# A change to a kernel

A Trainium2 kernel in raw Bass. Each change is traced through the code before it is run; then its result is given, and at the end why.

## The inputs

From the reference program:

~~~python
kernel_name = 'mk_decoder_preln_d4_seqx_r8_3357f6'
~~~

The reference program's inputs, by name, type and shape:

~~~text
x: float32 [8, 128, 128]
ctx_1024: float32 [8, 128, 128]
mask_BxSxS2_bf0: bool [8, 128, 128]
L0_attn_Wq: float32 [128, 1024]
L0_attn_Wkv: float32 [128, 64]
L0_attn_null_kv: float32 [64]
L0_attn_Wout: float32 [1024, 128]
L0_xattn_Wk: float32 [128, 128]
L0_xattn_bk: float32 [128]
L0_xattn_Wq: float32 [128, 128]
L0_xattn_bq: float32 [128]
L0_xattn_Wv: float32 [128, 128]
L0_xattn_bv: float32 [128]
L0_xattn_W1: float32 [128, 512]
L0_xattn_b1: float32 [512]
L0_xattn_W2: float32 [512, 128]
L0_xattn_b2: float32 [128]
L0_ffn_w_gate: float32 [512, 128]
L0_ffn_w_up: float32 [512, 128]
L0_ffn_w_down: float32 [128, 512]
L1_attn_in_proj_w: float32 [644, 128]
L1_attn_conv_w: float32 [384, 4]
L1_attn_conv_b: float32 [384]
L1_attn_init_states: float32 [4, 64, 64]
L1_attn_dt_bias: float32 [4]
L1_attn_A_log: float32 [4]
L1_attn_D: float32 [4]
L1_attn_norm_w: float32 [256]
L1_attn_out_proj_w: float32 [128, 256]
L1_xattn_wq_w: float32 [128, 128]
L1_xattn_wq_b: float32 [128]
L1_xattn_wk_w: float32 [128, 128]
L1_xattn_wk_b: float32 [128]
L1_xattn_wv_w: float32 [128, 128]
L1_xattn_wv_b: float32 [128]
L1_xattn_wo_w: float32 [128, 128]
L1_xattn_wo_b: float32 [128]
L1_ffn_router_scale: float32 [128]
L1_ffn_router_w: float32 [128, 8]
L1_ffn_gating_w: float32 [8, 2, 256, 128]
L1_ffn_linear_w: float32 [8, 256, 128]
L1_ffn_per_expert_scale: float32 [8]
L2_attn_Wq: float32 [128, 768]
L2_attn_Wk: float32 [128, 768]
L2_attn_Wv: float32 [128, 1536]
L2_attn_Wg: float32 [128, 1536]
L2_attn_Wo: float32 [1536, 128]
L2_attn_conv_q: float32 [768, 4]
L2_attn_conv_k: float32 [768, 4]
L2_attn_conv_v: float32 [1536, 4]
L2_attn_Wgk: float32 [128, 12]
L2_attn_Wb: float32 [128, 12]
L2_attn_b_b: float32 [12]
L2_attn_A_log: float32 [12]
L2_attn_dt_bias: float32 [12]
L2_attn_g_norm_weight: float32 [128]
L2_xattn_w_q: float32 [128, 128]
L2_xattn_b_q: float32 [128]
L2_xattn_w_k: float32 [128, 128]
L2_xattn_b_k: float32 [128]
L2_xattn_w_v: float32 [128, 128]
L2_xattn_b_v: float32 [128]
L2_xattn_w_o: float32 [128, 128]
L2_xattn_b_o: float32 [128]
L2_ffn_router_w: float32 [64, 128]
L2_ffn_correction_bias: float32 [64]
L2_ffn_up_w: float32 [64, 128, 64]
L2_ffn_down_w: float32 [64, 64, 128]
L2_ffn_shared_up_w: float32 [128, 256]
L2_ffn_shared_down_w: float32 [256, 128]
L3_attn_w_r: float32 [128, 128]
L3_attn_w_k: float32 [128, 128]
L3_attn_w_v: float32 [128, 128]
L3_attn_w_g: float32 [128, 128]
L3_attn_w_o: float32 [128, 128]
L3_attn_time_maa_k: float32 [128]
L3_attn_time_maa_v: float32 [128]
L3_attn_time_maa_r: float32 [128]
L3_attn_time_maa_g: float32 [128]
L3_attn_time_decay: float32 [16]
L3_attn_time_faaaa: float32 [16]
L3_attn_ln_g: float32 [128]
L3_attn_ln_b: float32 [128]
L3_xattn_Wq: float32 [128, 128]
L3_xattn_Wk: float32 [128, 128]
L3_xattn_Wv: float32 [128, 128]
L3_xattn_Wo: float32 [128, 128]
L3_ffn_W1: float32 [8, 128, 512]
L3_ffn_b1: float32 [8, 512]
L3_ffn_W2: float32 [8, 512, 128]
L3_ffn_b2: float32 [8, 128]
L3_ffn_Wr: float32 [128, 8]
L3_ffn_br: float32 [8]
~~~

## The kernel

This version passes the check below. Parts that the changes do not touch are left out, as marked.

~~~python
import numpy as np
import concourse.bass as bass
from concourse import mybir
F32 = mybir.dt.float32
BF16 = mybir.dt.bfloat16
U8 = mybir.dt.uint8
ALU = mybir.AluOpType
ACT = mybir.ActivationFunctionType
X = mybir.AxisListType.X
B, T, D = 8, 128, 128
H, HD = 16, 8
TOK = B * T
# ... lines 13 to 48 left out
class Pack:
    def __init__(self, tile, places, loaded):
        self.tile, self.places, self.loaded = tile, places, loaded
# ... lines 52 to 63 left out
def layer_norm(nc, g, st, loads, awaited):
    norm = Norm(nc, g, st)
    with nc.Block() as block:
        @block.sync
        def _(sp):
            start_loads(sp, loads, awaited)
        @block.vector
        def _(dve):
            for half in range(2):
                norm.center(dve, half)
            for half in range(2):
                norm.variance(dve, half)
            for half in range(2):
                norm.scale(dve, half)
        @block.gpsimd
        def _(pool):
            norm.set_power(pool)
            for half in range(2):
                norm.invert(pool, half)
        @block.tensor
        def _(pe):
            for half in range(2):
                norm.turn(pe, half, g.bank[half])
        @block.scalar
        def _(act):
            for half in range(2):
                norm.square(act, half)
            for half in range(2):
                norm.keep(act, half, g.bank[half])
def start_loads(sp, loads, awaited):
    for pack, source in loads:
        sp.dma_start(pack.tile, source).then_inc(pack.loaded, 16)
    for pack in awaited:
        sp.wait_ge(pack.loaded, 16)
def turn_context(nc, g, loads):
    with Stage(nc, "context") as st:
        ctx = st.sb("ctx", [T, B, D])
        loaded, turned = st.sem("loaded"), st.sem("turned")
        with nc.Block() as block:
            @block.sync
            def _(sp):
                sp.dma_start(g.const.tile, g.dram["const"]).then_inc(g.const.loaded, 16)
                sp.dma_start(g.x[:], g.dram["x"].rearrange("b t d -> t b d")).then_inc(g.x_loaded, 16)
                sp.dma_start(ctx[:], g.dram["ctx_1024"].rearrange("b t d -> t b d")).then_inc(loaded, 16)
                for pack, source in loads:
                    sp.dma_start(pack.tile, source).then_inc(pack.loaded, 16)
                sp.dma_start(g.mask8[:], g.dram["mask"].rearrange("b q k -> q b k")).then_inc(g.mask_loaded, 16)
            @block.tensor
            def _(pe):
                pe.wait_ge(g.const.loaded, 16)
                pe.wait_ge(loaded, 16)
                for half in range(2):
                    for j in range(4):
                        last = nc.tensor.transpose(g.bank[half][:, j * T:(j + 1) * T], ctx[:, 4 * half + j, :], g.ident)
                    last.then_inc(turned, 1)
            @block.scalar
            def _(act):
                for half in range(2):
                    act.wait_ge(turned, half + 1)
                    nc.scalar.activation(g.ctxT[:, half * HALF:(half + 1) * HALF], g.bank[half][:], ACT.Copy)
            @block.vector
            def _(dve):
                dve.wait_ge(g.const.loaded, 16)
                dve.wait_ge(g.x_loaded, 16)
                nc.vector.tensor_copy(g.ident_bf[:], g.ident)
                nc.vector.tensor_copy(g.causal_bf[:, 0, :], g.const["neg_causal"])
                nc.vector.tensor_copy(g.shifted_bf[:, 0, :], g.const["neg_shifted"])
                nc.vector.tensor_reduce(g.in_group[:], g.const["head"].rearrange("p (i r) -> p r i", r=4), X, ALU.add)
            @block.gpsimd
            def _(pool):
                nc.gpsimd.memset(g.ones_slots[:], 0.0)
                pool.drain()
                for s in range(4):
                    nc.gpsimd.memset(g.ones_slots[:, s, s * HD:(s + 1) * HD], 1.0)
def multi_query_attention(nc, g, w, st):
    NH, DH, Q = 16, 64, 4
# ... lines 140 to 153 left out
        st.sem(s) for s in ("proj", "kept_even", "kept_odd", "kv_made", "null_made", "null_kept"))
# ... lines 155 to 157 left out
        st.sem(s) for s in names)
    bank = g.bank
    with nc.Block() as block:
        @block.gpsimd
        def _(pool):
            nc.gpsimd.memset(kv[:, :, DH:DH + 1], 1.0)
        @block.tensor
        def _(pe):
            pe.wait_ge(w.loaded, 16)
# ... lines 167 to 187 left out
        def _(act):
            for m in range(0, 2 * (NH // 2 + 1), 2):
                act.wait_ge(proj, m + 1)
                dst = qT[:, m // 2, :] if m // 2 < NH // 2 else kvT[:]
                nc.scalar.activation(dst[:, 0:HALF], bank[m % 6][:], ACT.Copy).then_inc(kept_even, 1)
        @block.vector
        def _(dve):
            for m in range(1, 2 * (NH // 2 + 1), 2):
                dve.wait_ge(proj, m + 1)
                dst = qT[:, m // 2, :] if m // 2 < NH // 2 else kvT[:]
                nc.vector.tensor_copy(dst[:, HALF:TOK], bank[m % 6][:]).then_inc(kept_odd, 1)
            dve.wait_ge(kv_made, 1)
            nc.vector.tensor_copy(kv[:, :, 0:DH], rows_of(bank[6][:], B))
            dve.wait_ge(null_made, 1)
            nc.vector.tensor_copy(null_q[:], bank[7][:, 0:NH]).then_inc(null_kept, 1)
            dve.wait_ge(null_made, 2)
            nc.vector.tensor_copy(null_score[:], rows_of(bank[7][:, 0:B * NH], B))
# ... lines 205 to 208 left out
    with nc.Block() as block:
        @block.gpsimd
        def _(pool):
            def stage(n, u):
# ... lines 213 to 216 left out
            def step(i, r):
                if has_unit(i, r, -2, PER) and (r + 2) % UN == 0:
                    m, n, u, q, e = unit_of(i, r + 2)
                    stage(n, u)
# ... lines 221 to 227 left out
            stage(0, 0)
# ... lines 229 to 280 left out
        def _(act):
            def stage(n, u):
# ... lines 283 to 285 left out
            def step(i, r):
                if has_unit(i, r, -2, PER) and (r + 2) % UN == 0:
                    m, n, u, q, e = unit_of(i, r + 2)
                    stage(n, u)
# ... lines 290 to 294 left out
                if has_unit(i, r, 0, PER):
                    m, n, u, q, e = unit_of(i, r)
                    act.wait_ge(centered, done(m))
                    nc.scalar.activation(p[:, e, :], p[:, e, :], ACT.Exp, scale=SCALE).then_inc(exped, 1)
# ... lines 299 to 304 left out
            stage(0, 0)
# ... lines 306 to 341 left out
class Norm:
    def __init__(self, nc, g, st):
        self.nc, self.g = nc, g
        (self.centered, self.squared, self.var_ready, self.rstd_ready, self.h_ready, self.turned, self.hT_kept,
         self.power_set) = (st.sem("norm_" + s) for s in ("centered", "squared", "var_ready", "rstd_ready", "h_ready",
                                                          "turned", "hT_kept", "power_set"))
        self.total, self.mean, self.sq, self.sumsq, self.var, self.rstd, self.power = g.norm_scratch
    def center(self, dve, half):
        nc, g, b = self.nc, self.g, slice(4 * half, 4 * half + 4)
        nc.vector.tensor_reduce(self.total[:, b], g.x[:, b, :], X, ALU.add)
        dve.drain()
        nc.vector.tensor_scalar(self.mean[:, b], self.total[:, b], 1.0 / D, None, ALU.mult)
        dve.drain()
        nc.vector.tensor_tensor(g.h[:, b, :], g.x[:, b, :], bc(self.mean[:, b], 2, D),
                                ALU.subtract).then_inc(self.centered, 1)
    def square(self, act, half):
        b = slice(4 * half, 4 * half + 4)
        act.wait_ge(self.centered, half + 1)
        self.nc.scalar.activation(self.sq[:, b, :], self.g.h[:, b, :], ACT.Square).then_inc(self.squared, 1)
    def variance(self, dve, half, eps=1e-5):
        nc, b = self.nc, slice(4 * half, 4 * half + 4)
        dve.wait_ge(self.squared, half + 1)
        nc.vector.tensor_reduce(self.sumsq[:, b], self.sq[:, b, :], X, ALU.add)
        dve.drain()
        nc.vector.tensor_scalar(self.var[:, b], self.sumsq[:, b], 1.0 / D, eps, ALU.mult, ALU.add).then_inc(self.var_ready, 1)
    def set_power(self, pool):
        self.nc.gpsimd.memset(self.power[:], -0.5).then_inc(self.power_set, 1)
    def invert(self, pool, half):
        b = slice(4 * half, 4 * half + 4)
        pool.wait_ge(self.power_set, 1)
        pool.wait_ge(self.var_ready, half + 1)
        self.nc.gpsimd.tensor_tensor(self.rstd[:, b], self.var[:, b], self.power[:, b], ALU.pow).then_inc(self.rstd_ready, 1)
    def scale(self, dve, half):
        nc, g, b = self.nc, self.g, slice(4 * half, 4 * half + 4)
        dve.wait_ge(self.rstd_ready, half + 1)
        nc.vector.tensor_tensor(g.h[:, b, :], g.h[:, b, :], bc(self.rstd[:, b], 2, D), ALU.mult).then_inc(self.h_ready, 1)
    def turn(self, pe, half, bank):
        pe.wait_ge(self.h_ready, half + 1)
        for j in range(4):
            last = self.nc.tensor.transpose(bank[:, j * T:(j + 1) * T], self.g.h[:, 4 * half + j, :], self.g.ident)
        last.then_inc(self.turned, 1)
    def keep(self, act, half, bank):
        act.wait_ge(self.turned, half + 1)
        self.nc.scalar.activation(self.g.hT[:, half * HALF:(half + 1) * HALF], bank[:], ACT.Copy).then_inc(self.hT_kept, 1)
def small_head_attention(nc, g, w, st, scale, keys_from, mask=None, mask_source=None, out_weight=None):
    PAIRS = 2 * B
    norm = Norm(nc, g, st)
# ... lines 389 to 397 left out
        st.sem(s) for s in ("cleared", "shift_ready", "mask_ready", "q_made", "q_kept", "k_made", "k_kept", "k_kept_too",
                            "kT_kept", "v_made", "v_kept", "biased", "scored", "centered", "exped", "turned", "pT_kept",
                            "mixed", "raw_kept", "sums_turned", "inverted", "widened", "spread", "normed", "projected",
                            "added"))
    bank = g.bank
# ... lines 403 to 411 left out
    with nc.Block() as block:
        @block.sync
        def _(sp):
            start_loads(sp, st.loads, [])
        @block.gpsimd
        def _(pool):
            norm.set_power(pool)
# ... lines 419 to 421 left out
            pool.wait_ge(w.loaded, 16)
# ... lines 423 to 426 left out
            norm.invert(pool, 0)
            norm.invert(pool, 1)
# ... lines 429 to 442 left out
        def _(pe):
# ... lines 444 to 452 left out
            def make_queries(half):
                pe.wait_ge(norm.hT_kept, half + 1)
# ... lines 455 to 477 left out
            def turn(P):
# ... lines 479 to 514 left out
            pe.wait_ge(w.loaded, 16)
# ... lines 516 to 518 left out
            norm.turn(pe, 0, hT_bank[0])
# ... lines 520 to 524 left out
            norm.turn(pe, 1, hT_bank[1])
# ... lines 526 to 528 left out
            for P in range(PAIRS + 4):
# ... lines 530 to 538 left out
                if P < PAIRS:
                    turn(P)
# ... lines 541 to 543 left out
        def _(act):
            def keep_keys():
                act.wait_ge(shift_ready, 1)
                act.wait_ge(k_made, 1)
                for r in range(4):
                    nc.scalar.activation(ks[:, r, 0:HALF], k_bank[0][:], ACT.Identity, bias=shift[:, r:r + 1],
                                         scale=g.in_group[:, r:r + 1]).then_inc(k_kept, 1)
# ... lines 551 to 558 left out
            def weigh(P):
                for m in (2 * P, 2 * P + 1):
                    act.wait_ge(centered, m + 1)
                    nc.scalar.activation(p[:, m % 4, :], p[:, m % 4, :], ACT.Exp, scale=scale).then_inc(exped, 1)
            def keep(P):
                n = P // 2
                if P % 2 == 0 and n >= 2:
                    act.wait_ge(mixed, n - 1)
                for e in range(2):
                    act.wait_ge(turned, 2 * P + e + 1)
                    nc.scalar.activation(pT[:, n % 2, 2 * (P % 2) + e, :], tps[e][:], ACT.Copy).then_inc(pT_kept, 1)
# ... lines 570 to 574 left out
            norm.square(act, 0)
            norm.square(act, 1)
            if not keys_here:
                keep_keys()
            norm.keep(act, 0, hT_bank[0])
# ... lines 580 to 583 left out
            norm.keep(act, 1, hT_bank[1])
# ... lines 585 to 587 left out
            for P in range(PAIRS + 1):
                if P < PAIRS:
                    weigh(P)
# ... lines 591 to 594 left out
                if P < PAIRS:
                    keep(P)
        @block.vector
        def _(dve):
            def center(P):
# ... lines 600 to 609 left out
            def invert(n):
                dve.wait_ge(sums_turned, n + 1)
                if n >= 2:
                    dve.wait_ge(widened, n - 1)
                nc.vector.reciprocal(inv[:, n % 2, :], rows_of(mix_part(n, TURNED), H)[:, :, 0]).then_inc(inverted, 1)
# ... lines 615 to 623 left out
            norm.center(dve, 0)
            norm.center(dve, 1)
            norm.variance(dve, 0)
            norm.variance(dve, 1)
            norm.scale(dve, 0)
            norm.scale(dve, 1)
            for P in range(PAIRS + 4):
                n = P // 2
                if P < PAIRS:
                    center(P)
                if P % 2 == 1 and n - 2 >= 0 and out_weight is not None:
                    add(n - 2)
                if P % 2 == 1 and 1 <= n <= B:
                    invert(n - 1)
# ... lines 638 to 640 left out
def cross_attention(nc, g, w, st):
    small_head_attention(nc, g, w, st, HD ** -0.5, g.ctxT, out_weight=w["wo"])
def masked_cross_attention(nc, g, w, st):
    mask = st.sb("mask", [T, B, T], BF16)
    small_head_attention(nc, g, w, st, HD ** -0.5, g.ctxT, lambda n: mask[:, n, :], (mask, g.mask8), out_weight=w["wo"])
def attention_with_mlp(nc, g, w, st):
    NJ = 4
    bank = g.bank
# ... lines 649 to 669 left out
        def _(act):
            for m in range(2 * NJ):
                j, half = m % NJ, m // NJ
                act.wait_ge(up, m + 1)
                nc.scalar.activation(hid[:, j, half * HALF:(half + 1) * HALF], bank[m % 6][:], ACT.Gelu,
                                     bias=w["b1"][:, j:j + 1]).then_inc(kept, 1)
        @block.vector
        def _(dve):
            nc.vector.tensor_tensor(g.x[:], g.x[:], bc(w["b2"], 1, B), ALU.add)
            dve.drain()
            for half in range(2):
                b = slice(4 * half, 4 * half + 4)
                dve.wait_ge(down, half + 1)
                nc.vector.tensor_tensor(g.x[:, b, :], g.x[:, b, :], rows_of(bank[6 + half][:], 4), ALU.add)
class SoftmaxRouter:
    E = 8
    def __init__(self, nc, g, w, st):
        self.nc, self.g, self.w = nc, g, w
        E = self.E
        self.combine = st.sb("combine", [T, B, E])
        self.logit, self.best, self.keep = st.sb("logit", [T, B, E]), st.sb("best", [T, B, 8]), st.sb("keep", [T, B, E])
        self.total, self.combT = st.sb("total", [T, B]), st.sb("combT", [E, TOK])
# ... lines 692 to 695 left out
    def tensor(self, pe):
        nc, g, w = self.nc, self.g, self.w
        for b in range(B):
            last = nc.tensor.matmul(g.bank[7][:, b * self.E:(b + 1) * self.E], g.hT[:, b * T:(b + 1) * T], w["router"],
                                    start=True, stop=True)
        last.then_inc(self.made, 1)
    def turn_weights(self, pe):
        nc, g = self.nc, self.g
        pe.wait_ge(self.routed, 1)
        for b in range(B):
            last = nc.tensor.transpose(g.bank[6 + b // 4][0:self.E, (b % 4) * T:(b % 4 + 1) * T], self.combine[:, b, :],
# ... lines 707 to 715 left out
    def scalar(self, act):
        act.wait_ge(self.centered, 1)
        self.nc.scalar.activation(self.logit[:], self.logit[:], ACT.Exp).then_inc(self.exped, 1)
    def keep_weights(self, act):
        act.wait_ge(self.combine_turned, 1)
        for half in range(2):
            last = self.nc.scalar.activation(self.combT[:, half * HALF:(half + 1) * HALF],
                                             self.g.bank[6 + half][0:self.E, :], ACT.Copy)
        last.then_inc(self.combT_kept, 1)
    def vector(self, dve):
        nc, g, w, E = self.nc, self.g, self.w, self.E
        logit, best, keep, total = self.logit, self.best, self.keep, self.total
        dve.wait_ge(self.made, 1)
        nc.vector.tensor_tensor(logit[:], rows_of(g.bank[7][:, 0:B * E], B), bc(w["br"], 1, B), ALU.add)
        dve.drain()
        for b in range(B):
            nc.vector.max(best[:, b, :], logit[:, b, :])
        dve.drain()
        nc.vector.tensor_tensor(keep[:], logit[:], best[:, :, 1:2].to_broadcast([T, B, E]), ALU.is_ge)
        dve.drain()
        nc.vector.tensor_tensor(logit[:], logit[:], best[:, :, 0:1].to_broadcast([T, B, E]),
                                ALU.subtract).then_inc(self.centered, 1)
        dve.wait_ge(self.exped, 1)
        nc.vector.tensor_tensor(keep[:], keep[:], logit[:], ALU.mult)
        dve.drain()
        nc.vector.tensor_reduce(total[:], keep[:], X, ALU.add)
        dve.drain()
        nc.vector.reciprocal(total[:], total[:])
        dve.drain()
        nc.vector.tensor_tensor(self.combine[:], keep[:], bc(total[:], 2, E), ALU.mult).then_inc(self.routed, 1)
# ... lines 746 to 750 left out
class RenormedRouter:
    E = 8
    def __init__(self, nc, g, w, st):
        self.nc, self.g, self.w = nc, g, w
        E = self.E
        self.combine = st.sb("combine", [T, B, E])
        self.sq, self.meansq, self.rms = st.sb("sq", [T, B, D]), st.sb("meansq", [T, B]), st.sb("rms", [T, B])
        self.power, self.router = st.sb("power", [T, B]), st.sb("router", [D, E])
        self.logit, self.best, self.keep = st.sb("logit", [T, B, E]), st.sb("best", [T, B, 8]), st.sb("keep", [T, B, E])
        self.total, self.fix = st.sb("total", [T, B]), st.sb("fix", [T, B])
        self.power_set, self.squared, self.rms_ready, self.router_ready, self.made, self.centered, self.exped = (
            st.sem(s) for s in ("power_set", "squared", "rms_ready", "router_ready", "made", "centered", "exped"))
    def gpsimd(self, pool):
        nc = self.nc
        nc.gpsimd.memset(self.power[:], -0.5).then_inc(self.power_set, 1)
        pool.wait_ge(self.power_set, 1)
        pool.wait_ge(self.squared, 1)
        nc.gpsimd.tensor_tensor(self.rms[:], self.meansq[:], self.power[:], ALU.pow).then_inc(self.rms_ready, 1)
    def tensor(self, pe):
        nc, g = self.nc, self.g
        pe.wait_ge(self.router_ready, 1)
        for b in range(B):
            last = nc.tensor.matmul(g.bank[7][:, b * self.E:(b + 1) * self.E], g.hT[:, b * T:(b + 1) * T], self.router[:],
                                    start=True, stop=True)
        last.then_inc(self.made, 1)
# ... lines 776 to 785 stand in the diff
        dve.drain()
# ... lines 787 to 792 stand in the diff
        dve.drain()
        for b in range(B):
            nc.vector.max(best[:, b, :], logit[:, b, :])
        dve.drain()
        nc.vector.tensor_tensor(keep[:], logit[:], best[:, :, 1:2].to_broadcast([T, B, E]), ALU.is_ge)
        dve.drain()
        nc.vector.tensor_tensor(logit[:], logit[:], best[:, :, 0:1].to_broadcast([T, B, E]),
                                ALU.subtract).then_inc(self.centered, 1)
        dve.wait_ge(self.exped, 1)
        nc.vector.tensor_tensor(keep[:], keep[:], logit[:], ALU.mult)
        dve.drain()
        nc.vector.tensor_reduce(total[:], keep[:], X, ALU.add)
        dve.drain()
        nc.vector.tensor_scalar(fix[:], total[:], 0.0, None, ALU.is_le)
        dve.drain()
        nc.vector.tensor_tensor(total[:], total[:], fix[:], ALU.add)
        dve.drain()
        nc.vector.reciprocal(total[:], total[:])
        dve.drain()
        nc.vector.tensor_tensor(keep[:], keep[:], bc(total[:], 2, E), ALU.mult)
        dve.drain()
        nc.vector.tensor_tensor(self.combine[:], keep[:], bc(w["expert_scale"], 1, B), ALU.mult)
def route_grouped_top8(nc, g, w, st, combine):
    E, G = 64, 8
    bank = g.bank
    score, biased, chosen = st.sb("score", [T, B, E]), st.sb("biased", [T, B, E]), st.sb("chosen", [T, B, E])
    rest = st.sb("rest", [T, B, E])
    top1, top2, count = st.sb("top1", [T, B * G]), st.sb("top2", [T, B * G]), st.sb("count", [T, B * G])
    gsum, gbest, gkeep = st.sb("gsum", [T, B, G]), st.sb("gbest", [T, B, 8]), st.sb("gkeep", [T, B * G])
    best, total = st.sb("best", [T, B, 8]), st.sb("total", [T, B])
    made, sigmoid_ready = st.sem("made"), st.sem("sigmoid_ready")
    groups = lambda t: t[:].rearrange("p b (g e) -> p (b g) e", e=G)
    with nc.Block() as block:
        @block.tensor
        def _(pe):
            pe.wait_ge(w.loaded, 16)
            for b in range(B):
                last = nc.tensor.matmul(bank[0][:, b * E:(b + 1) * E], g.hT[:, b * T:(b + 1) * T], w["router"],
                                        start=True, stop=True)
            last.then_inc(made, 1)
        @block.scalar
        def _(act):
            act.wait_ge(made, 1)
            nc.scalar.activation(score[:], rows_of(bank[0][:], B), ACT.Sigmoid).then_inc(sigmoid_ready, 1)
        @block.vector
        def _(dve):
# ... lines 839 to 864 left out
            for b in range(B):
                nc.vector.max(best[:, b, :], biased[:, b, :])
            dve.drain()
            for b in range(B):
                nc.vector.match_replace(rest[:, b, :], best[:, b, :], biased[:, b, :], NEG)
# ... lines 870 to 874 left out
            nc.vector.tensor_reduce(total[:], chosen[:], X, ALU.add)
            dve.drain()
            nc.vector.tensor_scalar(total[:], total[:], 1e-20, None, ALU.add)
            dve.drain()
            nc.vector.reciprocal(total[:], total[:])
            dve.drain()
            nc.vector.tensor_scalar(total[:], total[:], 2.5, None, ALU.mult)
            dve.drain()
            nc.vector.tensor_tensor(combine[:, :, 0:E], chosen[:], bc(total[:], 2, E), ALU.mult)
def squared_experts(nc, g, w, st, combine, widths):
    UN = len(widths)
    bank = g.bank
# ... lines 887 to 890 left out
        st.sem(s) for s in ("staged", "hidden", "part", "weighed", "scaled", "turned", "aT_kept", "summed", "added"))
# ... lines 892 to 981 left out
            credit(dve, scaled, added)
            pipeline(dve, step, PER, LAG)
def many_experts(nc, g, w, st):
    combine = st.sb("combine", [T, B, 68])
    with nc.Block() as block:
        @block.gpsimd
        def _(pool):
            nc.gpsimd.memset(combine[:, :, 64:68], 1.0)
    route_grouped_top8(nc, g, w, st, combine)
# ... lines 991 to 997 stand in the diff
    up, out = bank[0:4], bank[4:6]
    UNITS = 2 * E
# ... lines 1000 to 1007 stand in the diff
            def project_up(m):
                half, ex, u = unit(m)
                for j in range(2 * TILES):
                    if m >= 1:
                        freed = activated if j < TILES else gated
                        pe.wait_ge(freed, TILES * (m - 1) + j % TILES + 1)
                    at = (2 * TILES * ex + j) * 128
                    nc.tensor.matmul(up[j][:], w["up"][:, at:at + 128], g.hT[:, half * HALF:(half + 1) * HALF],
                                     start=True, stop=True).then_inc(hidden, 1)
            def project_down(m):
                half, ex, u = unit(m)
                pe.wait_ge(gated, TILES * (m + 1))
                if m >= 2:
                    pe.wait_ge(added, m - 1)
                for b in range(4):
                    for j in range(TILES):
                        at = (TILES * ex + j) * D
# ... lines 1025 to 1041 stand in the diff
                        act.wait_ge(gated, TILES * (m - 2) + j + 1)
                    nc.scalar.activation(act_out[:, u, j, :], up[j][:], ACT.Gelu_apprx_tanh).then_inc(activated, 1)
        @block.vector
        def _(dve):
            def gate(m):
                half, ex, u = unit(m)
                if m >= 2:
                    dve.wait_ge(summed, m - 1)
                for j in range(TILES):
                    dve.wait_ge(activated, TILES * m + j + 1)
                    dve.wait_ge(hidden, 2 * TILES * m + TILES + j + 1)
                    nc.vector.tensor_tensor(aT[:, u, j, :], up[TILES + j][:], act_out[:, u, j, :],
                                            ALU.mult).then_inc(gated, 1)
            def weigh(m):
                half, ex, u = unit(m)
                dve.wait_ge(summed, m + 1)
                dve.drain()
                for b in range(4):
                    seq = 4 * half + b
                    last = nc.vector.scalar_tensor_tensor(g.x[:, seq, :], out[u][:, b * D:(b + 1) * D],
# ... lines 1062 to 1076 stand in the diff
    rows_loaded, rows_turned, shift_kept, hidden, activated, summed, added = (
        st.sem(s) for s in ("rows_loaded", "rows_turned", "shift_kept", "hidden", "activated", "summed", "added"))
    up, out = bank[0:4], bank[4:6]
    UNITS, LATE = 2 * E, 3
    bias_at = w.places["b1"][0]
# ... lines 1082 to 1087 stand in the diff
                "o (a b) -> (o a) b", a=E * TILES)).then_inc(rows_loaded, 16)
        @block.tensor
        def _(pe):
            def project_up(m):
                half, ex, u = unit(m)
                for j in range(TILES):
                    if m >= 1:
                        pe.wait_ge(activated, TILES * (m - 1) + j + 1)
                    at = (TILES * ex + j) * 128
                    nc.tensor.matmul(up[j][:], w["up"][:, at:at + 128], g.hT[:, half * HALF:(half + 1) * HALF],
                                     start=True, stop=True).then_inc(hidden, 1)
            def project_down(m):
                half, ex, u = unit(m)
                pe.wait_ge(activated, TILES * (m + 1))
                if m >= 2:
                    pe.wait_ge(added, m - 1)
                for b in range(4):
                    for j in range(TILES):
                        at = (TILES * ex + j) * D
                        last = nc.tensor.matmul(out[u][:, b * D:(b + 1) * D], aT[:, u, j, b * T:(b + 1) * T],
# ... lines 1108 to 1117 stand in the diff
                if m == LATE:
                    route.turn_weights(pe)
                project_down(m)
                if m == LATE:
# ... lines 1122 to 1133 stand in the diff
                    act.wait_ge(hidden, TILES * m + j + 1)
                    nc.scalar.activation(aT[:, u, j, :], up[j][:], ACT.Gelu,
                                         bias=shift[:, TILES * ex + j:TILES * ex + j + 1]).then_inc(activated, 1)
                if m == LATE + 1:
                    route.keep_weights(act)
        @block.vector
        def _(dve):
            def weigh(m):
                half, ex, u = unit(m)
                dve.wait_ge(summed, m + 1)
                dve.drain()
                for b in range(4):
                    seq = 4 * half + b
                    last = nc.vector.scalar_tensor_tensor(g.x[:, seq, :], out[u][:, b * D:(b + 1) * D],
# ... lines 1148 to 1153 stand in the diff
                if m == LATE:
                    dve.drain()
                    route.add_biases(dve)
def ternary_ffn(nc, g, w, st):
    INNER = 512
    bank = g.bank
    mats = ("gate", "up", "down")
    rowsum = st.sb("rowsum", [128, 3])
    unit, unit_inv = st.sb("unit", [128, 3]), st.sb("unit_inv", [128, 3])
# ... lines 1163 to 1167 left out
        st.sem(s) for s in ("summed", "means", "quantised", "turned", "hqT_kept"))
    with nc.Block() as block:
        @block.tensor
        def _(pe):
            pe.wait_ge(summed, 1)
            nc.tensor.matmul(bank[2][:, 0:3], g.const["ones"], rowsum[:], start=True, stop=True).then_inc(means, 1)
            for half in range(2):
                pe.wait_ge(quantised, 1)
                for j in range(4):
                    last = nc.tensor.transpose(g.bank_bf[half][:, j * T:(j + 1) * T], hq[:, 4 * half + j, :],
                                               g.ident_bf[:])
                last.then_inc(turned, 1)
        @block.scalar
        def _(act):
            for half in range(2):
                act.wait_ge(turned, half + 1)
                nc.scalar.activation(hqT[:, half * HALF:(half + 1) * HALF], g.bank_bf[half][:, 0:HALF], ACT.Copy)
        @block.vector
        def _(dve):
            dve.wait_ge(w.loaded, 16)
# ... lines 1188 to 1221 left out
        st.sem(s) for s in ("hidden", "silu_ready", "rounded", "prod_turned", "prodT_kept", "made", "added"))
    gate, up, tps, out = bank[0:2], bank[2:4], g.bank_bf[4:6], bank[6:8]
# ... lines 1224 to 1226 left out
    with nc.Block() as block:
        @block.tensor
        def _(pe):
            def step(i, r):
                if has_unit(i, r, 0, PER):
                    n, u = sequence(i, r)
                    pe.wait_ge(rounded, done(n - 2))
                    for at, j in ((gate[u], 0), (up[u], 1)):
# ... lines 1235 to 1255 left out
        def _(act):
            def step(i, r):
                if has_unit(i, r, 0, PER):
# ... lines 1259 to 1261 left out
                    nc.scalar.activation(gated[:, u, :], gate[u][:], ACT.Silu,
                                         scale=gate_scale[:, bass.ds(n, 1)]).then_inc(silu_ready, 1)
# ... lines 1264 to 1299 left out
def time_mix(nc, g, w, st):
    bank = g.bank
# ... lines 1302 to 1305 left out
    v, gate = st.sb("v", [T, B, D]), st.sb("gate", [T, B, D])
# ... lines 1307 to 1309 left out
        st.sem(s) for s in ("bonus_ready", "projT", "proj", "blended", "rates", "powers", "powers_ready"))
    hT3 = rows_of(g.hT[:], B)
    vh = rows_of(g.region_a[:, 0:2 * H * (D + HD)], 2)
    with nc.Block() as block:
        @block.gpsimd
        def _(pool):
            pool.wait_ge(w.loaded, 16)
            nc.gpsimd.tensor_tensor(bonus[:], bc(g.ident, 1, H), bc(w["bonus"], 2, T), ALU.mult).then_inc(bonus_ready, 1)
            nc.gpsimd.memset(vh[:], 0.0)
        @block.vector
        def _(dve):
            dve.wait_ge(w.loaded, 16)
# ... lines 1322 to 1355 left out
        def _(act):
            act.wait_ge(w.loaded, 16)
            nc.scalar.activation(rate[:], w["decay"], ACT.Exp).then_inc(rates, 1)
            act.wait_ge(powers, 1)
            nc.scalar.activation(weight[:], weight[:], ACT.Exp, scale=-1.0).then_inc(powers_ready, 1)
# ... lines 1361 to 1363 left out
            for half in range(2):
                act.wait_ge(proj, 3 + half)
                nc.scalar.activation(gate[:, 4 * half:4 * half + 4, :], rows_of(bank[6 + half][:], 4), ACT.Silu)
# ... lines 1367 to 1372 left out
        st.sem(x) for x in ("oT_kept", "o_made", "staged", "staged_too", "scored", "decayed", "summed", "var_ready", "rstd_ready", "y_ready", "y_turned",
                            "yT_kept", "made", "added"))
# ... lines 1375 to 1380 left out
    with nc.Block() as block:
        @block.gpsimd
        def _(pool):
            def stage(n, u):
                nc.gpsimd.tensor_tensor(rs[:, u, 0:H // 2, :], bc(rT[:, bass.ds(n * T, T)], 1, H // 2),
                                        bc(g.const["head"][:, 0:H // 2], 2, T), ALU.mult).then_inc(staged, 1)
            def step(i, r):
                if has_unit(i, r, -3, PER) and (r + 3) % UN == 0:
                    m, n, u, q, e = unit_of(i, r + 3)
                    pool.wait_ge(scored, done(UN * (n - 2) + UN - 1))
                    stage(n, u)
# ... lines 1392 to 1397 left out
            stage(0, 0)
# ... lines 1399 to 1437 left out
        def _(act):
            def stage(n, u):
# ... lines 1440 to 1442 left out
                for h in range(H // 2, H):
                    last = nc.scalar.activation(rs[:, u, h, :], rT[:, bass.ds(n * T, T)], ACT.Copy,
                                                scale=g.const["head"][:, h:h + 1])
                last.then_inc(staged_too, 1)
            def step(i, r):
# ... lines 1448 to 1451 left out
                if has_unit(i, r, -2, PER) and (r + 2) % UN == 0:
                    m, n, u, q, e = unit_of(i, r + 2)
                    act.wait_ge(summed, done(UN * (n - 2) + UN - 1))
                    stage(n, u)
# ... lines 1456 to 1461 left out
            stage(0, 0)
            pipeline(act, step, PER, LAG)
        @block.vector
        def _(dve):
# ... lines 1466 to 1481 left out
            def norm_outputs(n, u):
# ... lines 1483 to 1490 left out
                nc.vector.tensor_tensor(y[:, u, :], y[:, u, :], gate[:, n, :], ALU.mult).then_inc(y_ready, 1)
# ... lines 1492 to 1510 left out
def softplus_tail(nc, dve, e, u, log_u, fix):
    nc.vector.tensor_scalar(u, u, -1.0, None, ALU.add)
    dve.drain()
    nc.vector.tensor_scalar(fix, u, 0.0, None, ALU.is_equal)
    dve.drain()
    nc.vector.tensor_tensor(u, u, fix, ALU.add)
    nc.vector.tensor_tensor(log_u, log_u, fix, ALU.add)
# ... lines 1518 to 1522 left out
def state_space(nc, g, w, st):
    NH, DH, DS, TAPS = 4, 64, 64, 4
    DI = NH * DH
    bank = g.bank
# ... lines 1527 to 1529 left out
    dt, e, u1, log_u, fix = (st.sb(x, [T, B, NH]) for x in ("dt", "e", "u1", "log_u", "fix"))
# ... lines 1531 to 1533 left out
        st.sem(x) for x in ("proj", "raw_kept", "convolved", "z_made", "z_kept", "dt_made", "pads_set", "abs_ready",
                            "e_ready", "u_ready", "log_ready", "rate_ready"))
    with nc.Block() as block:
        @block.gpsimd
        def _(pool):
            nc.gpsimd.memset(raw[:, :, :, 0:TAPS - 1], 0.0).then_inc(pads_set, 1)
        @block.tensor
        def _(pe):
            pe.wait_ge(w.loaded, 16)
# ... lines 1543 to 1562 left out
        def _(act):
            act.wait_ge(w.loaded, 16)
            nc.scalar.activation(rate[:], w["a_log"], ACT.Exp).then_inc(rate_ready, 1)
            act.wait_ge(abs_ready, 1)
            nc.scalar.activation(e[:], e[:], ACT.Exp, scale=-1.0).then_inc(e_ready, 1)
# ... lines 1568 to 1583 left out
        def _(dve):
            dve.wait_ge(w.loaded, 16)
# ... lines 1586 to 1594 left out
            softplus_tail(nc, dve, e[:], u1[:], log_u[:], fix[:])
# ... lines 1596 to 1618 left out
    sq, meansq, rstd, power = st.sb("sq", [T, DI]), st.sb("meansq", [T, 2]), st.sb("rstd", [T, 2]), st.sb("power", [T, 1])
    yT = st.sb("yT", [128, 2, 2, T])
    staged, exponents, prods, decay_ready, pairs, summed, y_made, rms_ready, y_ready, y_turned, yT_kept, made, added = (
        st.sem(x) for x in ("staged", "exponents", "prods", "decay_ready", "pairs", "summed", "y_made", "rms_ready", "y_ready",
                            "y_turned", "yT_kept", "made", "added"))
# ... lines 1624 to 1629 left out
    with nc.Block() as block:
        @block.gpsimd
        def _(pool):
            def step(i, r):
# ... lines 1634 to 1640 left out
                if has_unit(i, r, 2, PER):
                    n, u = sequence(i, r - 2)
                    pool.wait_ge(y_made, done(n))
                    nc.gpsimd.tensor_tensor(rstd[:, u:u + 1], meansq[:, u:u + 1], power[:], ALU.pow).then_inc(rms_ready, 1)
# ... lines 1645 to 1706 left out
        def _(dve):
            def step(i, r):
# ... lines 1709 to 1730 left out
                if has_unit(i, r, 1, PER):
# ... lines 1732 to 1741 left out
                    nc.vector.tensor_reduce(meansq[:, u:u + 1], sq[:], X, ALU.add)
                    dve.drain()
                    nc.vector.tensor_scalar(meansq[:, u:u + 1], meansq[:, u:u + 1], 1.0 / DI, 1e-5, ALU.mult,
# ... lines 1745 to 1747 left out
def delta_rule(nc, g, w, st):
    NH, DK, DV, TAPS, G, NB = 12, 64, 128, 4, 4, 32
# ... lines 1750 to 1753 left out
    bank, banks = g.bank, g.banks
# ... lines 1755 to 1757 left out
    rate, beta, e, u1, log_u, fix = (st.sb(x, [T, B, NH]) for x in ("rate", "beta", "e", "u1", "log_u", "fix"))
# ... lines 1759 to 1765 left out
    gate = from_spare(B * G * DV).rearrange("p (b d) -> p b d", b=B)
# ... lines 1767 to 1840 left out
    with nc.Block() as block:
# ... lines 1842 to 1919 left out
        def _(pe):
# ... lines 1921 to 2086 left out
            pe.wait_ge(w.loaded, 16)
# ... lines 2088 to 2131 left out
        def _(act):
            def scale_taps(M):
# ... lines 2134 to 2141 left out
                if M in pool_tiles:
# ... lines 2143 to 2146 left out
                    for i in range(3):
                        nc.scalar.activation(tap_scratch(M, i), projected(M), ACT.Copy, scale=taps[:, i:i + 1])
                nc.scalar.activation(tile_of(M), projected(M), ACT.Copy, scale=taps[:, 3:4]).then_inc(tapped, 1)
# ... lines 2150 to 2157 left out
            def keep_gate(k):
# ... lines 2159 to 2161 left out
                nc.scalar.activation(gate[:, n, :], bank_gate[n % 2], ACT.Silu).then_inc(gate_kept, 1)
# ... lines 2163 to 2175 left out
            def scale_values(k):
# ... lines 2177 to 2181 left out
                for h in range(G):
                    last = nc.scalar.activation(R[:, n, h, :], bank_values[u][:, h * DV:(h + 1) * DV], ACT.Copy,
                                                scale=unscale[:, n, h:h + 1])
# ... lines 2185 to 2215 left out
            def square(k):
                act.wait_ge(o_made, k + 1)
                after(act, var_ready, k)
                nc.scalar.activation(osq, flat(bank_out[k % 2]), ACT.Square).then_inc(squares_ready, 1)
# ... lines 2220 to 2223 left out
            act.wait_ge(w.loaded, 16)
# ... lines 2225 to 2229 left out
            nc.scalar.activation(e[:], e[:], ACT.Exp, scale=-1.0).then_inc(e_ready, 1)
            nc.scalar.activation(beta[:], beta[:], ACT.Exp, scale=-1.0).then_inc(beta_kept, 1)
# ... lines 2232 to 2247 left out
            for hg in range(GROUPS):
# ... lines 2249 to 2269 left out
                for s in range(B + 2):
# ... lines 2271 to 2281 left out
                    if 1 <= s <= B:
                        square(k - 1)
# ... lines 2284 to 2288 left out
        def _(dve):
# ... lines 2290 to 2400 left out
            def gate_outputs(k):
# ... lines 2402 to 2404 left out
                for h in range(G):
                    last = nc.vector.scalar_tensor_tensor(y[:, h, :], bank_out[u][:, h * DV:(h + 1) * DV], rstd[:, u, h:h + 1],
                                                          gate[:, n, h * DV:(h + 1) * DV], ALU.mult, ALU.mult)
# ... lines 2408 to 2421 left out
            def finish_rates():
                dve.wait_ge(log_ready, 1)
                softplus_tail(nc, dve, e[:], u1[:], log_u[:], fix[:])
# ... lines 2425 to 2428 left out
            dve.wait_ge(w.loaded, 16)
# ... lines 2430 to 2474 left out
                    if more and s <= B and s % 2 == 1:
                        tap(M, 2)
                    if more and s < B and s % 2 == 0:
                        tap(M + 1 if s else first + B + 4, 0)
                    if more and s == 6:
                        keep_norms(hg + 1)
STAGES = [
    ("L0_attn", multi_query_attention), ("L0_xattn", attention_with_mlp), ("L0_ffn", ternary_ffn),
    ("L1_attn", state_space), ("L1_xattn", cross_attention), ("L1_ffn", gated_experts),
# ... lines 2484 to 2489 stand in the diff
    g.banks = nc.alloc_psum_tensor("banks", [128, 8, HALF], F32)
    g.bank = [g.banks[:, n, :] for n in range(8)]
    g.bank_bf = [t[:].bitcast(BF16) for t in g.bank]
    sb = nc.alloc_sbuf_tensor
    g.x, g.h = sb("x", [T, B, D], F32), sb("h", [T, B, D], F32)
    g.hT, g.ctxT = sb("hT", [D, TOK], F32), sb("ctxT", [D, TOK], F32)
    g.ident_bf = sb("ident_bf", [T, T], BF16)
    g.causal_bf, g.shifted_bf = sb("causal_bf", [T, 1, T], BF16), sb("shifted_bf", [T, 1, T], BF16)
    g.in_group, g.ones_slots = sb("in_group", [128, 4], F32), sb("ones_slots", [T, 4, 32], F32)
    g.mask8 = sb("mask8", [T, B, T], U8)
    g.mask_loaded = nc.alloc_semaphore("mask_loaded")
    g.norm_scratch = [sb(f"norm_{n}", [T, B] + [D] * (n == "squares"), F32)
                      for n in ("total", "mean", "squares", "sumsq", "var", "rstd", "power")]
# ... lines 2503 to 2531 left out
    late = {"L1_attn": ["L2_attn"], "L2_xattn": ["L2_ffn", "L3_attn", "L3_xattn", "L3_ffn"]}
    late = {at: [n for n in names if n in packs] if at in packs else [] for at, names in late.items()}
    g.ident = g.const["ident"]
    early = [name for name, _ in run if not any(name in names for names in late.values())]
    early.insert(3, "tables")
    packs["tables"] = g.tables
    turn_context(nc, g, [(packs[n], dram[n]) for n in early])
    tables_from = next((name for name, _ in run if name in [n for n, _ in STAGES[3:]]), None)
    for name, stage in run:
# ... lines 2541 to 2547 stand in the diff
        @block.sync
        def _(sp):
            sp.dma_start(out.rearrange("b t d -> t b d"), g.x[:]).then_inc(stored, 16)
            sp.wait_ge(stored, 16)
def constants():
    r, c = np.arange(128)[:, None], np.arange(128)[None, :]
    f = np.float32
    return [
        ("ident", np.eye(128, dtype=f)),
# ... lines 2557 to 2612 left out
def pieces_of(i):
# ... lines 2614 to 2617 left out
    return {
# ... lines 2619 to 2634 left out
        "L0_ffn": [("gate", i["L0_ffn_w_gate"].T), ("up", i["L0_ffn_w_up"].T),
# ... lines 2636 to 2677 left out
~~~

## The check

Each version is built for the chip and then run in the instruction-level simulator with its race detector on. The run must end, and the outputs must be finite and agree with the reference within bounds. A version can fail by a data race, a semaphore race, a deadlock, NaN or inf, wrong values, a read of memory that it has not written, or a refusal by the build. The simulator fills memory that was never written with NaN and refuses most reads of bytes that still belong to an earlier tile. The race detector takes semaphore waits and drains, with what follows from them, as order. Queue order serves between TensorE's matmuls and transposes, except in the row-tile case below; on another engine it does not order a compute instruction's write after an earlier compute instruction's read, whatever the distance. It also counts as data races, when nothing orders them, two engines on one PSUM bank and 32-partition quadrant, reads included; two matmuls from different row tiles of one tiling mode into one bank and quadrant; and two Pool instructions in which different Q7 cores both read or both write the same 16 partitions, the cores being counted from each operand's start partition. A wait on an engine's compute instruction covers its earlier compute instructions. Most reads of SBUF or PSUM bytes last written under another tensor's name are refused, padding included.

## Change 1, to the kernel above

~~~diff
--- before.py
+++ after.py
@@ -776,10 +776,10 @@
     def scalar(self, act):
         act.wait_ge(self.centered, 1)
         self.nc.scalar.activation(self.logit[:], self.logit[:], ACT.Exp).then_inc(self.exped, 1)
-    def vector(self, dve):
-        nc, g, w, E = self.nc, self.g, self.w, self.E
-        logit, best, keep, total, fix, meansq = self.logit, self.best, self.keep, self.total, self.fix, self.meansq
+    def square_rows(self, dve):
+        nc, g, w, meansq = self.nc, self.g, self.w, self.meansq
         dve.wait_ge(w.loaded, 16)
+        dve.drain()
         nc.vector.tensor_scalar(self.router[:], w["router"], w["router_scale"], float(D) ** -0.5,
                                 ALU.mult, ALU.mult).then_inc(self.router_ready, 1)
         nc.vector.tensor_tensor(self.sq[:], g.h[:], g.h[:], ALU.mult)
@@ -787,6 +787,9 @@
         nc.vector.tensor_reduce(meansq[:], self.sq[:], X, ALU.add)
         dve.drain()
         nc.vector.tensor_scalar(meansq[:], meansq[:], 1.0 / D, 1e-6, ALU.mult, ALU.add).then_inc(self.squared, 1)
+    def vector(self, dve):
+        nc, g, w, E = self.nc, self.g, self.w, self.E
+        logit, best, keep, total, fix = self.logit, self.best, self.keep, self.total, self.fix
         dve.wait_ge(self.rms_ready, 1)
         dve.wait_ge(self.made, 1)
         nc.vector.tensor_tensor(logit[:], rows_of(g.bank[7][:, 0:B * E], B), bc(self.rms[:], 2, E), ALU.mult)
@@ -991,7 +994,7 @@
     squared_experts(nc, g, w, st, combine, [HALF] * 8 + [256])
 def gated_experts(nc, g, w, st):
     E, TILES = 8, 2
-    route = RenormedRouter(nc, g, w, st)
+    norm, route = Norm(nc, g, st), RenormedRouter(nc, g, w, st)
     bank = g.bank
     act_out, aT = st.sb("act_out", [128, 2, TILES, HALF]), st.sb("aT", [128, 2, TILES, HALF])
     hidden, activated, gated, summed, added = (st.sem(s) for s in ("hidden", "activated", "gated", "summed", "added"))
@@ -1000,8 +1003,14 @@
     def unit(m):
         return m // E, m % E, m % 2
     with nc.Block() as block:
+        @block.sync
+        def _(sp):
+            start_loads(sp, st.loads, [])
         @block.gpsimd
         def _(pool):
+            norm.set_power(pool)
+            norm.invert(pool, 0)
+            norm.invert(pool, 1)
             route.gpsimd(pool)
         @block.tensor
         def _(pe):
@@ -1025,17 +1034,28 @@
                         last = nc.tensor.matmul(out[u][:, b * D:(b + 1) * D], aT[:, u, j, b * T:(b + 1) * T],
                                                 w["down"][:, at:at + D], start=(j == 0), stop=(j == TILES - 1))
                 last.then_inc(summed, 1)
+            pe.wait_ge(w.loaded, 16)
+            norm.turn(pe, 0, bank[6])
+            pe.wait_ge(norm.hT_kept, 1)
+            project_up(0)
+            norm.turn(pe, 1, out[0])
+            pe.wait_ge(norm.hT_kept, 2)
             route.tensor(pe)
-            project_up(0)
             for m in range(UNITS):
                 if m + 1 < UNITS:
                     project_up(m + 1)
                 project_down(m)
         @block.scalar
         def _(act):
-            route.scalar(act)
+            norm.square(act, 0)
+            norm.square(act, 1)
+            norm.keep(act, 0, bank[6])
             for m in range(UNITS):
                 half, ex, u = unit(m)
+                if m == 1:
+                    norm.keep(act, 1, out[0])
+                if m == 2:
+                    route.scalar(act)
                 for j in range(TILES):
                     act.wait_ge(hidden, 2 * TILES * m + j + 1)
                     if m >= 2:
@@ -1062,15 +1082,22 @@
                                                           route.combine[:, seq, ex:ex + 1], g.x[:, seq, :],
                                                           ALU.mult, ALU.add)
                 last.then_inc(added, 1)
+            norm.center(dve, 0)
+            norm.center(dve, 1)
+            norm.variance(dve, 0)
+            norm.variance(dve, 1)
+            norm.scale(dve, 0)
+            norm.scale(dve, 1)
+            route.square_rows(dve)
+            gate(0)
             route.vector(dve)
-            for m in range(UNITS):
+            for m in range(1, UNITS):
                 gate(m)
-                if m >= 1:
-                    weigh(m - 1)
+                weigh(m - 1)
             weigh(UNITS - 1)
 def wide_experts(nc, g, w, st):
     E, TILES = 8, 4
-    route = SoftmaxRouter(nc, g, w, st)
+    norm, route = Norm(nc, g, st), SoftmaxRouter(nc, g, w, st)
     bank = g.bank
     rows, shift = st.sb("rows", [E * TILES, 128]), st.sb("shift", [128, E * TILES])
     aT = st.sb("aT", [128, 2, TILES, HALF])
@@ -1082,6 +1109,11 @@
     def unit(m):
         return m // E, m % E, m % 2
     with nc.Block() as block:
+        @block.gpsimd
+        def _(pool):
+            norm.set_power(pool)
+            norm.invert(pool, 0)
+            norm.invert(pool, 1)
         @block.sync
         def _(sp):
             sp.dma_start(rows[:], g.dram["L3_ffn"][0:1, bias_at:bias_at + E * TILES * 128].rearrange(
@@ -1108,10 +1140,14 @@
                                                 w["down"][:, at:at + D], start=(j == 0), stop=(j == TILES - 1))
                 last.then_inc(summed, 1)
             pe.wait_ge(w.loaded, 16)
-            route.tensor(pe)
-            project_up(0)
             pe.wait_ge(rows_loaded, 16)
             nc.tensor.transpose(bank[6][:, 0:E * TILES], rows[:], g.ident[0:E * TILES, 0:E * TILES]).then_inc(rows_turned, 1)
+            norm.turn(pe, 0, out[0])
+            pe.wait_ge(norm.hT_kept, 1)
+            project_up(0)
+            norm.turn(pe, 1, out[1])
+            pe.wait_ge(norm.hT_kept, 2)
+            route.tensor(pe)
             for m in range(UNITS):
                 if m + 1 < UNITS:
                     project_up(m + 1)
@@ -1122,12 +1158,17 @@
                     route.weigh_biases(pe)
         @block.scalar
         def _(act):
-            route.scalar(act)
             act.wait_ge(rows_turned, 1)
             nc.scalar.activation(shift[:], bank[6][:, 0:E * TILES], ACT.Copy).then_inc(shift_kept, 1)
             act.wait_ge(shift_kept, 1)
+            norm.square(act, 0)
+            norm.square(act, 1)
+            norm.keep(act, 0, out[0])
+            norm.keep(act, 1, out[1])
             for m in range(UNITS):
                 half, ex, u = unit(m)
+                if m == 1:
+                    route.scalar(act)
                 if m >= 2:
                     act.wait_ge(summed, m - 1)
                 for j in range(TILES):
@@ -1148,6 +1189,12 @@
                                                           route.combine[:, seq, ex:ex + 1], g.x[:, seq, :],
                                                           ALU.mult, ALU.add)
                 last.then_inc(added, 1)
+            norm.center(dve, 0)
+            norm.center(dve, 1)
+            norm.variance(dve, 0)
+            norm.variance(dve, 1)
+            norm.scale(dve, 0)
+            norm.scale(dve, 1)
             route.vector(dve)
             for m in range(UNITS):
                 weigh(m)
@@ -2484,6 +2531,7 @@
     ("L2_attn", delta_rule), ("L2_xattn", cross_attention), ("L2_ffn", many_experts),
     ("L3_attn", time_mix), ("L3_xattn", masked_cross_attention), ("L3_ffn", wide_experts),
 ]
+NORM_INSIDE = [cross_attention, masked_cross_attention, attention_with_mlp, gated_experts, wide_experts]
 def build(nc, dram, out, layouts, first=0, last=12):
     g = Net()
     g.dram = dram
@@ -2541,7 +2589,7 @@
         with Stage(nc, name) as st:
             st.loads = [(packs[n], dram[n]) for n in late.get(name, [])]
             awaited = [g.tables] if name == tables_from else []
-            if stage not in (cross_attention, masked_cross_attention, attention_with_mlp):
+            if stage not in NORM_INSIDE:
                 layer_norm(nc, g, st, st.loads, awaited)
             stage(nc, g, packs[name], st)
     with nc.Block() as block:
~~~

### Trace

1. The diff, in order.
- `RenormedRouter.vector` is split. `square_rows` (wait on `w.loaded`, a new drain, then `router`, `sq`, `meansq`) comes first, and `vector` starts at `rms_ready`.
- `gated_experts` adds a `Norm`, a sync block with `start_loads(sp, st.loads, [])`, Pool `set_power`/`invert`, PE turns into `bank[6]` and `out[0]` (bank 4), ACT `square`/`keep`, with `route.scalar` moved to m == 2, and DVE norm work, then `square_rows`, `gate(0)`, `vector`, and a loop from 1.
- `wide_experts` adds the same norm work, with turns into `out[0]` and `out[1]` (banks 4, 5). `route.tensor` moves after `project_up(0)`, and `route.scalar` to m == 1.
- `NORM_INSIDE` drops the `layer_norm` call for both stages.

2. Does removing `layer_norm` lose a wait? It carried, in an `nc.Block()` of its own, the DMA starts in `st.loads`, the waits in `awaited`, and the norm. `late` names only L1_attn and L2_xattn as keys, so both feed-forward stages have empty loads; `wide_experts` starting none loses nothing. `awaited` holds tables only when `name == tables_from`, which for the full run is L1_attn (`STAGES[3]`). That stage still calls `layer_norm`.

3. Names and semaphores: `Norm` makes `norm_`-prefixed semaphores and uses the global `g.norm_scratch`. The router's `power_set`, `squared`, `sq`, `power` are other names, so no count is shared. `Norm` was built on the same `st` before, inside `layer_norm`, so the number of semaphores is unchanged and no SBUF is added.

4. Pool in gated: memset of `norm.power`, `power_set` to 1, `invert(0)` waits `var_ready` 1, `invert(1)` waits 2, then `route.gpsimd` waits `squared`. DVE emits `var_ready` twice before `scale`, which needs `rstd_ready`; `squared` comes after `scale`. Does Pool block DVE? No: `invert` precedes the router's wait. All Pool operands are SBUF, starting at partition 0, so each core keeps its own partitions.

5. `g.h` in gated: `center` writes it, ACT `square` reads it after `centered`, and `scale` rewrites it after `rstd_ready`, which follows `var_ready`, which follows `squared`. So the rewrite is ordered after ACT's read. `square_rows` reads `g.h` on DVE after `scale(1)` wrote it. The Trainium skill's Vector page says the pipeline DRAIN does not make a same-engine read after write safe; the explicit `dve.drain()` before the read supplies the order. Within `square_rows`, drains stand after `sq` and after the reduce.

6. PE in gated, first trip. `norm.turn(pe, 0, bank[6])` waits `h_ready` 1; `hT_kept` 1 comes from ACT after reading bank 6. `project_up(0)` reads `hT[:, 0:512]` and writes banks 0-3, bringing `hidden` to 4. `norm.turn(pe, 1, out[0])` writes bank 4, then PE waits `hT_kept` 2. On ACT, `keep(1)` sits at m == 1, after the two activations of m = 0, which need `hidden` 1 and 2. Those were incremented before the turn, so ACT arrives. `keep(1)` writes columns 512:1024, disjoint from anything `project_up(0)` reads. `project_down(0)` writes bank 4 only after `hT_kept` 2, so the bank is free of ACT.

7. `route.tensor` in gated waits `router_ready`, raised in `square_rows`, which does not depend on PE beyond `w.loaded`. It reads the whole `hT` after `hT_kept` 2 and writes bank 7, which nothing else writes here. `pe.wait_ge(w.loaded, 16)` now precedes `project_up(0)`, covering the read of `w["up"]` that formerly followed `router_ready`.

8. Can gated deadlock around `route.vector`? DVE does `gate(0)` first: `activated` 1, 2 and `hidden` 3, 4 are available; `gated` becomes 2. PE `project_up(1)` needs `activated` 1, 2 and `gated` 1, 2: met, `hidden` 8. `project_down(0)` needs `gated` 2: met, `summed` 1. `project_up(2)` then waits for `activated` 3 and 4, and `gated` 3. ACT at m = 1 needs `hidden` 5, 6: met, `activated` 4. At m = 2 ACT runs `route.scalar`, waiting `centered`. DVE has `rms_ready` and `made` and gives `centered`; ACT gives `exped`; DVE finishes, then `gate(1)` raises `gated` to 4 and frees PE. The cycle opens.

9. Middle and last trips in gated. `gate(2)` waits `summed` 1 and `activated` 5; ACT m = 2 needs `hidden` 9 from `project_up(2)`, issued before `project_down(1)`. `project_down(2)` waits `added` 1 from `weigh(0)`, which precedes `gate(2)`. At m = 8, `project_up(8)` reads half 1 of `hT`, kept long before. The last unit, m = 15: `gate(15)`, `weigh(14)`, then `weigh(15)` waits `summed` 16, the total of sixteen `project_down` calls. Every unit is gated once: 0 outside, 1 to 15 in the loop.

10. `combine` and `g.x`: the final product of `vector` has no increment, but `weigh(0)` drains before it reads `combine`. That drain also separates `center`'s reads of `g.x` from `weigh`'s writes. `act_out` and up banks: `project_up(1)` overwrites banks 2, 3 only after `gated`, so DVE's `gate(0)` read is ordered.

11. wide, PE: rows transpose into bank 6, turn 0 into bank 4, wait `hT_kept` 1, `project_up(0)` (banks 0-3), turn 1 into bank 5, wait `hT_kept` 2, `route.tensor` into bank 7. ACT: `rows_turned`, shift, two squares, `keep(0)`, `keep(1)`, then m = 0. `keep(1)` waits `turned` 2, which needs `h_ready` 2, `hT_kept` 1 from `keep(0)`, and `project_up(0)`, whose m = 0 form waits on nothing. Neither `project_down` reaches banks 4, 5 before `hT_kept` 2.

12. wide, DVE and ACT: `route.vector` waits `made`, then `exped`, which ACT gives at m == 1 after four m = 0 activations (`hidden` 4, already there). PE meanwhile needs `activated` 4 for `project_up(1)`: met. `w["br"]` is read after `made`, which follows PE's `w.loaded`. At LATE = 3, `turn_weights` writes banks 6 and 7 after `routed`; the shift read of bank 6 precedes ACT's later `activated` counts that PE has waited on, and DVE's bank 7 read precedes `routed`. `project_down(2)` needs `added` 1 from `weigh(0)`, after `route.vector`, which does not wait for it.

13. wide, remaining norm orders: `squared`, `var_ready` and `rstd_ready` chain as in step 5. ACT's squares stand behind the row shift, which needs only the row DMA and PE's transpose, issued before any norm wait on PE. The bodies of `add_biases` and `weigh_biases` are left out, and the diff does not alter them.

14. Forecast: no fault survives. The riskiest new access is the second-half turn through bank 4 in gated with `keep` delayed to m == 1; `pe.wait_ge(norm.hT_kept, 2)` closes it, and `gate(0)` ahead of `route.vector` keeps the engines moving. The version is expected to pass.

Verdict before the run: it passes the check (chance of passing: 92 in 100).

### Result

The version passed the check. It also gave the right result on a Trainium2 chip.

## Why change 1 passed

A near version failed with a data race:

~~~text
RaceCondition: Single-core race (core 0)
READ(h) without proper synchronization with prior op WRITE(h) which is DVE instruction #710, but this READ is only synchronized with DVE instructions through #709.
Prior Instruction I-5654 : DVE TensorTensor wait:S[L1_ffn_norm_rstd_ready]>=1 out=[dt.float32@h_set:[[1024, 128], [1, 512]]] in=[dt.float32@h_set:[[1024, 128], [1, 512]], dt.float32@norm_rstd_set:[[8, 128], [1, 4], [0, 128]]] op=AluOpType.mult  update:S[L1_ffn_norm_h_ready]++1
Current Instruction I-5659 : DVE TensorTensor out=[dt.float32@L1_ffn_sq_set:[[1024, 128], [1, 1024]]] in=[dt.float32@h_set:[[1024, 128], [1, 1024]], dt.float32@h_set:[[1024, 128], [1, 1024]]] op=AluOpType.mult 
~~~

From that version to this one:

~~~diff
--- before.py
+++ after.py
@@ -780,4 +780,5 @@
         nc, g, w, meansq = self.nc, self.g, self.w, self.meansq
         dve.wait_ge(w.loaded, 16)
+        dve.drain()
         nc.vector.tensor_scalar(self.router[:], w["router"], w["router_scale"], float(D) ** -0.5,
                                 ALU.mult, ALU.mult).then_inc(self.router_ready, 1)
~~~

The easiest place to break is `square_rows`. In the old kernel `layer_norm` wrote `g.h` in an earlier `nc.Block()`, and the router's `nc.vector.tensor_tensor(self.sq[:], g.h[:], g.h[:], ALU.mult)` came in a later one. Now both stand on one DVE queue in one block, and `dve.wait_ge(w.loaded, 16)` concerns only a load.

The near version lacks just the new `dve.drain()` after that wait. Its message pairs the `sq` read (I-5659) with a multiply that writes 512 elements of `h` after waiting `rstd_ready]>=1`. In `scale`, `half + 1` equal to 1 means half 0, so the write is `norm.scale(dve, 0)`. The order that did exist fits the code: `scale(1)` waits for 2 from Pool's second `invert`, which waits for `var_ready` 2 from `variance(1)`, likely #709. Neither `scale` write is covered by that chain.

The deciding rule is from the check, which takes waits and drains as order. The Trainium skill's Vector page says the automatic pipeline flush leaves a same-engine read after write unsafe, but also that one intervening Vector op removed the stale read it measured; the `router` scaling stands between here, so the page alone would not condemn the near version. The explicit drain covers both halves. Elsewhere the new orders hold: `pe.wait_ge(norm.hT_kept, 2)` guards bank 4, and `gate(0)` before `route.vector` lets PE finish `project_up(1)` and run `project_down(0)` without waiting for the routing. ACT would reach `route.scalar` without it, since `hidden` 5 and 6 need only `activated` 1 and 2.

The trace in hindsight. Step 5 decided it: it named the read of `g.h` after `scale` and closed it with the explicit `dve.drain()`, which is the very line the near version lacks. The pass settles for the simulator the doubt in steps 8 and 12 about moving `route.scalar` behind the first two units in gated and the first in wide, and the bank 4 and 5 reuse in steps 6 and 11. Step 13 left the bodies of `add_biases` and `weigh_biases` unread, and said so.

To carry over. When work from an earlier block is merged into the block that consumes it, look for a drain or wait between each Vector write and the later Vector read of the same tensor; a wait on an unrelated load does not supply it.
